# A change to a kernel

A Trainium2 kernel in Tile for eight cores. Each change is traced through the code before it is run; then its result is given, and at the end why.

## The inputs

From the reference program:

~~~python
kernel_name = 'mk_macaron_d1_jaxref_r8_b293f8'
~~~

The reference program's inputs, by name, type and shape, before any split over the cores:

~~~text
L0_attn_x: bfloat16 [2, 2048, 128]
L0_attn_rope_cos: bfloat16 [508, 4]
L0_attn_rope_sin: bfloat16 [508, 4]
L0_attn_wq: bfloat16 [128, 128]
L0_attn_wk: bfloat16 [128, 128]
L0_attn_wv: bfloat16 [128, 128]
L0_attn_wo: bfloat16 [128, 128]
L0_attn_q_norm_w: bfloat16 [8]
L0_attn_k_norm_w: bfloat16 [8]
L0_ffn_gate_w: bfloat16 [8, 128]
L0_ffn_w_gate: bfloat16 [8, 128, 176]
L0_ffn_w_up: bfloat16 [8, 128, 176]
L0_ffn_w_down: bfloat16 [8, 176, 128]
L0_ffn_sw_gate: bfloat16 [128, 176]
L0_ffn_sw_up: bfloat16 [128, 176]
L0_ffn_sw_down: bfloat16 [176, 128]
L0_ffn_shared_gate_w: bfloat16 [1, 128]
~~~

## The kernel

This version passes the check below.

~~~python
import math
import numpy as np
import ml_dtypes
import concourse.tile as tile
import concourse.bass as bass
from concourse import mybir
A = mybir.ActivationFunctionType
O = mybir.AluOpType
AX = mybir.AxisListType
BF = mybir.dt.bfloat16
F16 = mybir.dt.float16
F32 = mybir.dt.float32
I32 = mybir.dt.int32
GROUPS = [list(range(8))]
NCH = 13
SHIFT = 50.0
BG = 1.8
def input_shard_spec():
    return {}
def _selector():
    s = np.zeros((9, NCH * 128), np.float32)
    for i in range(1584):
        s[i // 176, i] = 1.0
    return s.astype(ml_dtypes.bfloat16)
def _rope_pad():
    t = np.zeros((64, 8), np.float32)
    t[:, 0:4] = 1.0
    return t.astype(ml_dtypes.bfloat16)
class Kern:
    def __init__(self, tc, ins, outs, cp, wp, pp):
        self.tc, self.nc, self.ins, self.out = tc, tc.nc, ins, outs[0]
        self.cp, self.wp, self.pp = cp, wp, pp
    def ps(self, tag, shape, dt, name):
        return self.pp.tile(shape, dt, name=name, tag=tag, bufs=3 if tag == "S" else 1)
    def identity(self):
        nc, cp = self.nc, self.cp
        ones = self.ones = cp.tile([128, 128], F32, name="ones")
        nc.gpsimd.memset(ones[:], 1.0)
        self.mhalf = cp.tile([128, 64], F32, name="mhalf")
        nc.gpsimd.memset(self.mhalf[:], -0.5)
        warm = cp.tile([128, 1], F32, name="warm")
        nc.scalar.activation(warm[:], ones[:, 0:1], A.Silu)
        self.id32 = cp.tile([128, 128], F32, name="id32")
        nc.gpsimd.affine_select(out=self.id32[:], in_=ones[:], compare_op=O.is_equal, fill=0.0, base=0,
                                pattern=[[-1, 128]], channel_multiplier=1)
        self.id16 = cp.tile([128, 128], F16, name="id16")
        nc.gpsimd.tensor_copy(self.id16[:], self.id32[:])
        self.idb = cp.tile([128, 128], BF, name="idb")
        nc.gpsimd.tensor_copy(self.idb[:], self.id32[:])
    def consts(self):
        nc, cp, ins = self.nc, self.cp, self.ins
        with self.tc.high_priority():
            self.identity()
        self.x0 = []
        warm = self.pewarm = cp.tile([128, 512], BF, name="pe_warm")
        nc.vector.memset(warm[:], 0.0)
        pw = self.ps("S", [128, 2, 512], F32, "pe_warm_out")
        for _ in range(16):
            nc.tensor.matmul(pw[:, 0, :], warm[:, 0:128], warm[:], start=True, stop=True)
        pid = nc.sync.partition_id()
        for h in range(2):
            xb = cp.tile([128, 2, 128], BF, name=f"xb{h}")
            x = ins["L0_attn_x"]
            nc.sync.dma_start(out=xb[0:64, 0, :], in_=x[h, bass.ds(pid * 64, 64), :])
            nc.sync.dma_start(out=xb[64:128, 0, :], in_=x[h, bass.ds(pid * 64 + 1536, 64), :])
            nc.sync.dma_start(out=xb[:, 1, :], in_=x[h, bass.ds(pid * 128 + 512, 128), :])
            self.x0.append(xb)
        gw = self.gw = cp.tile([9, 128], BF, name="gw")
        nc.scalar.dma_start(out=gw[0:8, :], in_=ins["L0_ffn_gate_w"][:, :])
        nc.scalar.dma_start(out=gw[8:9, :], in_=ins["L0_ffn_shared_gate_w"][:, :])
        self.wg = cp.tile([128, NCH * 128], BF, name="wg")
        self.wu = cp.tile([128, NCH * 128], BF, name="wu")
        for w, a, b in ((self.wg, "L0_ffn_w_gate", "L0_ffn_sw_gate"), (self.wu, "L0_ffn_w_up", "L0_ffn_sw_up")):
            eng = nc.scalar if w is self.wg else nc.sync
            eng.dma_start(out=w[:, 0:1408].rearrange("p (e i) -> p e i", e=8), in_=ins[a].rearrange("e h i -> h e i"))
            eng.dma_start(out=w[:, 1408:1584], in_=ins[b][:, :])
        self.sel = cp.tile([128, NCH * 128], BF, name="sel")
        nc.vector.memset(self.sel[:], 0.0)
        selt = self.nc.inline_tensor(_selector(), name="selt")
        nc.gpsimd.dma_start(out=self.sel[0:9, :], in_=selt[:, :])
        self.wd = cp.tile([128, NCH, 128], BF, name="wd")
        nc.sync.dma_start(out=self.wd[:, 0:11, :], in_=ins["L0_ffn_w_down"].rearrange("e i h -> (e i) h").rearrange("(c p) h -> p c h", p=128))
        nc.scalar.dma_start(out=self.wd[:, 11, :], in_=ins["L0_ffn_sw_down"][0:128, :])
        nc.scalar.dma_start(out=self.wd[0:48, 12, :], in_=ins["L0_ffn_sw_down"][128:176, :])
        wraw = self.wraw = cp.tile([128, 4, 128], BF, name="wraw")
        for i, n in enumerate(("wq", "wk", "wv", "wo")):
            (nc.sync if i % 2 else nc.scalar).dma_start(out=wraw[:, i, :], in_=ins["L0_attn_" + n][:, :])
        nw = cp.tile([128, 2, 8], BF, name="nw")
        for i, n in enumerate(("q_norm_w", "k_norm_w")):
            nc.gpsimd.dma_start(out=nw[:, i, :], in_=ins["L0_attn_" + n][:].unsqueeze(0).broadcast_to([128, 8]))
        dram = self.nc.dram_tensor("rope_tab", [512, 8], BF)
        padt = self.nc.inline_tensor(_rope_pad(), name="rope_pad")
        nc.gpsimd.dma_start(out=dram[0:4, :], in_=padt[0:4, :])
        nc.gpsimd.dma_start(out=dram[4:512, 0:4], in_=ins["L0_attn_rope_cos"][:, :])
        nc.gpsimd.dma_start(out=dram[4:512, 4:8], in_=ins["L0_attn_rope_sin"][:, :])
        pidg = nc.gpsimd.partition_id()
        rb = cp.tile([128, 8], BF, name="rb")
        nc.gpsimd.dma_start(out=rb[0:64, :], in_=padt[:, :])
        nc.gpsimd.dma_start(out=rb[64:128, :], in_=dram[bass.ds(pidg * 64, 64), :])
        self.cos = cp.tile([128, 8], F32, name="cos")
        self.sin = cp.tile([128, 8], F32, name="sin")
        c4 = self.cos[:].rearrange("p (d two) -> p d two", two=2)
        s4 = self.sin[:].rearrange("p (d two) -> p d two", two=2)
        for i in range(2):
            nc.gpsimd.tensor_copy(c4[:, :, i], rb[:, 0:4])
        nc.gpsimd.tensor_scalar(s4[:, :, 0], rb[:, 4:8], -1.0, None, op0=O.mult)
        nc.gpsimd.tensor_copy(s4[:, :, 1], rb[:, 4:8])
        self.wqk = cp.tile([128, 2, 16, 8], F32, name="wqk")
        nc.gpsimd.tensor_scalar(self.wqk[:, 0], nw[:, 0:1, :].broadcast_to([128, 16, 8]), 1.0 / math.sqrt(8.0), None, op0=O.mult)
        nc.gpsimd.tensor_copy(self.wqk[:, 1], nw[:, 1:2, :].broadcast_to([128, 16, 8]))
        self.wcos = cp.tile([128, 2, 16, 8], F32, name="wcos")
        self.wsin = cp.tile([128, 2, 16, 8], F32, name="wsin")
        for a in range(2):
            nc.gpsimd.tensor_tensor(self.wcos[:, a], self.wqk[:, a], self.cos[:].unsqueeze(1).broadcast_to([128, 16, 8]), op=O.mult)
            for i in range(2):
                nc.gpsimd.tensor_tensor(self.wsin[:, a, :, i::2], self.wqk[:, a, :, 1 - i::2], self.sin[:, i::2].unsqueeze(1).broadcast_to([128, 16, 4]), op=O.mult)
        self.qtok, self.ktok, self.vown, self.kall, self.vall, self.kown = [], [], [], [], [], []
        for h in range(2):
            q = cp.tile([128, 2, 4, 4, 32], F16, name=f"qtok{h}")
            k = cp.tile([128, 2, 2, 4, 32], F16, name=f"ktok{h}")
            v = cp.tile([128, 2, 16, 9], F16, name=f"vown{h}")
            nc.gpsimd.memset(q[:], 0.0)
            nc.gpsimd.memset(k[:], 0.0)
            nc.gpsimd.memset(k[:, :, :, :, 16], 1.0)
            nc.gpsimd.memset(v[:, :, :, 8], 1.0)
            self.qtok.append(q)
            self.ktok.append(k)
            self.vown.append(v)
            self.kown.append(cp.tile([128, 2, 256], F16, name=f"kown{h}"))
            self.kall.append(cp.tile([128, 8, 2, 256], F16, name=f"kall{h}"))
            self.vall.append(cp.tile([128, 8, 2 * 16 * 9], F16, name=f"vall{h}"))
        self.cTs = [cp.tile([128, 256], F16, name=f"cT{i}") for i in range(2)]
        self.qz = [cp.tile([128, 4, 4, 64], F16, name=f"qz{i}") for i in range(2)]
        for z in self.cTs + self.qz:
            nc.gpsimd.memset(z[:], 0.0)
        self.nc_ = 0
        self.hold = self.tail = False
        self.gwT = None
    def prep_gate(self):
        nc, cp, gw = self.nc, self.cp, self.gw
        pt = self.ps("pv", [128, 9], BF, "pt_gw")
        nc.tensor.transpose(pt[:], gw[:], self.idb[0:9, 0:9])
        self.gwT = cp.tile([128, 9], BF, name="gwT")
        nc.vector.tensor_copy(self.gwT[:, 0:8], pt[:, 0:8])
        nc.vector.tensor_scalar(self.gwT[:, 8:9], pt[:, 8:9], 0.5, None, op0=O.mult)
    def prep_weights(self):
        nc, cp, wraw = self.nc, self.cp, self.wraw
        pw = self.ps("pv", [128, 4, 128], BF, "pt_w")
        for i in range(4):
            nc.tensor.transpose(pw[:, i, :], wraw[:, i, :], self.idb[:])
        self.wqkvo = cp.tile([128, 512], BF, name="wqkvo")
        nc.vector.tensor_copy(self.wqkvo[:], pw[:].rearrange("p a b -> p (a b)"))
    def rsqrt(self, x, scale, eps, n, pre, power=False, pool=True):
        nc, wp = self.nc, self.wp
        v = wp.tile([128, n], F32, name=pre + "_rv", tag=f"rs_v{n}", bufs=2)
        nc.vector.tensor_scalar(v[:], x, scale, eps, op0=O.mult, op1=O.add)
        y = wp.tile([128, n], F32, name=pre + "_rs", tag=f"rs_y{n}", bufs=2)
        if power:
            nc.gpsimd.tensor_tensor(y[:], v[:], self.mhalf[:, 0:n], op=O.pow)
            return y
        sh = wp.tile([128, n], I32, name=pre + "_sh", tag=f"rs_sh{n}", bufs=2)
        nc.vector.tensor_scalar(sh[:], v[:].bitcast(I32), 1, None, op0=O.logical_shift_right)
        nc.vector.tensor_scalar(y[:].bitcast(I32), sh[:], -1.0, float(0x5F3759DF), op0=O.mult, op1=O.add)
        t = wp.tile([128, n], F32, name=pre + "_t", tag=f"rs_t{n}", bufs=2)
        if n > 2 and pool:
            g = nc.gpsimd
            for _ in range(2):
                g.tensor_tensor(t[:], y[:], y[:], op=O.mult)
                g.tensor_tensor(t[:], t[:], v[:], op=O.mult)
                g.tensor_scalar(t[:], t[:], -0.5, 1.5, op0=O.mult, op1=O.add)
                g.tensor_tensor(y[:], y[:], t[:], op=O.mult)
            return y
        for _ in range(2):
            nc.vector.tensor_tensor(t[:], y[:], y[:], op=O.mult)
            nc.vector.scalar_tensor_tensor(t[:], v[:], -0.5, t[:], op0=O.mult, op1=O.mult)
            nc.vector.scalar_tensor_tensor(y[:], t[:], 1.5, y[:], op0=O.add, op1=O.mult)
        return y
    def ln_steps(self, x, pre, split, res):
        nc, wp = self.nc, self.wp
        g = nc.gpsimd
        st = wp.tile([128, 2, 6], F32, name=pre + "_st", tag="ln_st", bufs=2)
        mv = wp.tile([128, 2, 2], F32, name=pre + "_mv", tag="ln_mv", bufs=2)
        for j in range(2):
            nc.vector.bn_stats(st[:, j, :], x[:, j, :])
        yield 0.5
        for j in range(2):
            nc.vector.bn_aggr(mv[:, j, :], st[:, j, :])
        rs = self.rsqrt(mv[:, :, 1], 1.0, 1e-5, 2, pre, True)
        yield 1.0
        hi = wp.tile([128, 2, 128], F16, name=pre + "_hi", tag="ln_hi", bufs=2)
        if not split:
            for j in range(2):
                nc.vector.tensor_scalar(hi[:, j, :], x[:, j, :], mv[:, j, 0:1], rs[:, j:j + 1], op0=O.subtract, op1=O.mult)
            res.append((hi, None))
            yield 0.5
            return
        xn = wp.tile([128, 2, 128], F32, name=pre + "_xn", tag="ln_xn", bufs=2)
        for j in range(2):
            nc.vector.tensor_scalar(xn[:, j, :], x[:, j, :], mv[:, j, 0:1], rs[:, j:j + 1], op0=O.subtract, op1=O.mult)
        yield 0.5
        nc.vector.tensor_copy(hi[:], xn[:])
        lo = wp.tile([128, 2, 128], F16, name=pre + "_lo", tag="ln_lo", bufs=2)
        g.tensor_tensor(lo[:], xn[:], hi[:], op=O.subtract)
        res.append((hi, lo))
        yield 1.0
    def gating(self, lg, pre, bg, tag="m"):
        nc, wp = self.nc, self.wp
        e = nc.gpsimd if bg else nc.vector
        t8 = wp.tile([128, 2, 8], F32, name=pre + "_t8", tag="f_t8", bufs=2)
        for j in range(2):
            nc.vector.max(t8[:, j, :], lg[:, j, 0:8])
        yield 0.4
        nb = wp.tile([128, 2], F32, name=pre + "_nb", tag="f_nb", bufs=2)
        e.tensor_tensor(nb[:], t8[:, :, 0], t8[:, :, 1], op=O.add)
        e.tensor_scalar(nb[:], nb[:], -0.5, None, op0=O.mult)
        e.memset(t8[:, :, 2:8], 3.0e38)
        yield 0.7 * bg
        rp = wp.tile([128, 2, 8], F32, name=pre + "_rp", tag="f_rp", bufs=2)
        for j in range(2):
            nc.vector.match_replace(rp[:, j, :], t8[:, j, :], lg[:, j, 0:8], -3.0e38)
        mk = wp.tile([128, 2, 9], F32, name=pre + "_mk", tag="f_mk", bufs=2)
        e.memset(mk[:], 1.0)
        nc.vector.tensor_tensor(mk[:, :, 0:8], rp[:], lg[:, :, 0:8], op=O.not_equal)
        th = wp.tile([128, 2, 9], F32, name=pre + "_th", tag="f_th", bufs=2)
        for j in range(2):
            nc.scalar.activation(th[:, j, 0:8], lg[:, j, 0:8], A.Tanh, bias=nb[:, j:j + 1], scale=1.0)
        nc.scalar.activation(th[:, :, 8], lg[:, :, 8], A.Tanh)
        yield 2.0 * bg
        yield 2.0 * bg
        c = wp.tile([128, 2, 9], F16, name=pre + "_c", tag="f_c", bufs=2)
        nc.vector.scalar_tensor_tensor(c[:], th[:], 1.0, mk[:], op0=O.add, op1=O.mult)
        yield 0.5
        pc = self.ps(tag, [9, 256], F16, pre + "_pc")
        for j in range(2):
            nc.tensor.transpose(pc[:, j * 128:(j + 1) * 128], c[:, j, :], self.id16[:])
        self.cT = self.cTs[self.nc_ % 2]
        self.nc_ += 1
        nc.vector.tensor_copy(self.cT[0:9, :], pc[:])
        yield 0.5
    def spread(self, cT, pre):
        nc = self.nc
        d = nc.dram_tensor(pre + "_cd", [9, 256], F16)
        nc.sync.dma_start(out=d[:, :], in_=cT[0:9, :])
        cb = self.cp.tile([128, NCH, 256], F16, name=pre + "_cb")
        for e in range(9):
            a, end = 176 * e, 176 * e + 176
            while a < end:
                n = min(end, (a // 128 + 1) * 128) - a
                nc.sync.dma_start(out=cb[a % 128:a % 128 + n, a // 128, :], in_=d[e:e + 1, :].broadcast_to([n, 256]))
                a += n
        return cb
    def ffn_bg(self, x, y, pre):
        bg = True
        nc, wp = self.nc, self.wp
        res = []
        yield from self.ln_steps(x, pre, True, res)
        hi, lo = res[0]
        pt = self.ps("m", [128, 4, 128], F16, pre + "_pt")
        for j in range(2):
            nc.tensor.transpose(pt[:, j, :], hi[:, j, :], self.id16[:])
        xT = wp.tile([128, 4, 128], F16, name=pre + "_xT", tag="f_xT", bufs=2)
        for j in range(2):
            nc.tensor.transpose(pt[:, 2 + j, :], lo[:, j, :], self.id16[:])
        nc.vector.tensor_copy(xT[:], pt[:])
        xhT = xT[:, 0:2, :].rearrange("p a b -> p (a b)")
        yield 0.4
        pl = self.ps("m", [128, 2, 16], F32, pre + "_pl")
        for j in range(2):
            nc.tensor.matmul(pl[:, j, 0:9], xT[:, j, :], self.gwT[:], start=True, stop=False)
            nc.tensor.matmul(pl[:, j, 0:9], xT[:, 2 + j, :], self.gwT[:], start=False, stop=True)
        lg = wp.tile([128, 2, 9], F32, name=pre + "_lg", tag="f_lg", bufs=2)
        nc.vector.tensor_copy(lg[:], pl[:, :, 0:9])
        yield 0.3
        yield from self.gating(lg, pre, bg)
        cT = self.cT
        hh = wp.tile([128, NCH, 256], F16, name=pre + "_h", tag="f_h", bufs=2)
        cb = self.spread(cT, pre)
        for c0 in range(0, NCH, 2):
            n = min(2, NCH - c0)
            rows = 128 if n == 2 else 48
            def mm(w, rhs, name):
                if self.tail:
                    p = self.ps("S", [128, 2, 512], F32, f"{pre}_{name}{c0}")[:, 0, :]
                    for i in range(n):
                        cc = c0 + i
                        nc.tensor.matmul(p[0:rows, i * 256:(i + 1) * 256], w[:, cc * 128:cc * 128 + rows], rhs, start=True, stop=True)
                    return p[0:rows, 0:n * 256]
                p = self.ps("m", [128, 512], F32, f"{pre}_{name}{c0}")
                for i in (*range(n), 0):
                    cc = c0 + i
                    nc.tensor.matmul(p[0:rows, i * 256:(i + 1) * 256], w[:, cc * 128:cc * 128 + rows], rhs, start=True, stop=True)
                return p[0:rows, 0:n * 256]
            def tl(name):
                return wp.tile([128, 512], F16, name=f"{pre}_{name}{c0}", tag="f_" + name, bufs=2)[0:rows, 0:n * 256]
            hv = hh[0:rows, c0:c0 + n, :].rearrange("p a b -> p (a b)")
            sg = tl("sgb")
            G = mm(self.wg, xhT, "g")
            if self.tail:
                nc.scalar.activation(sg, G, A.Silu)
                yield 0
                U = mm(self.wu, xhT, "u")
                nc.vector.tensor_tensor(hv, U, sg, op=O.mult)
                yield 0
                continue
            th = tl("th")
            nc.scalar.activation(th, G, A.Tanh, scale=0.5)
            nc.vector.scalar_tensor_tensor(sg, th, 1.0, G, op0=O.add, op1=O.mult)
            yield 1.6
            U = mm(self.wu, xhT, "u")
            nc.vector.scalar_tensor_tensor(hv, U, 0.5, sg, op0=O.mult, op1=O.mult)
            yield 1.5
        for c0 in range(0, NCH, 4):
            m = min(4, NCH - c0)
            rows = 128 if m == 4 else 48
            hv = hh[0:rows, c0:c0 + m, :]
            nc.vector.tensor_tensor(hv, hv, cb[0:rows, c0:c0 + m, :], op=O.mult)
            yield 0.3
        po = self.ps("pv" if self.tail else "m", [128, 2, 128], F32, pre + "_po")
        self.hold = True
        for j in range(2):
            for cc in range(NCH):
                rows = 128 if cc < 12 else 48
                nc.tensor.matmul(po[:, j, :], hh[0:rows, cc, j * 128:(j + 1) * 128], self.wd[0:rows, cc, :], start=(cc == 0), stop=(cc == NCH - 1))
                if cc in (4, 9) or (cc == NCH - 1 and not j):
                    yield 0.5 * bg
        nc.vector.scalar_tensor_tensor(y, po[:], 0.25, x[:], op0=O.mult, op1=O.add)
        self.hold = False
        yield 0.4
    def ffn_fg(self, x, y, pre, power=True, late=False):
        nc, wp, V = self.nc, self.wp, self.nc.vector
        st = wp.tile([128, 2, 6], F32, name=pre + "_st", tag="ln_st", bufs=2)
        mv = wp.tile([128, 2, 2], F32, name=pre + "_mv", tag="ln_mv", bufs=2)
        for j in range(2):
            V.bn_stats(st[:, j, :], x[:, j, :])
        for j in range(2):
            V.bn_aggr(mv[:, j, :], st[:, j, :])
        rs = self.rsqrt(mv[:, :, 1], 1.0, 1e-5, 2, pre, power)
        yield
        if self.gwT is None:
            self.prep_gate()
        hi = wp.tile([128, 2, 128], F16, name=pre + "_hi", tag="ln_hi", bufs=2)
        for j in range(2):
            V.tensor_scalar(hi[:, j, :], x[:, j, :], mv[:, j, 0:1], rs[:, j:j + 1], op0=O.subtract, op1=O.mult)
        yield
        pt = self.ps("S" if late else "m", [128, 4, 128], F16, pre + "_pt")
        xT = wp.tile([128, 4, 128], F16, name=pre + "_xT", tag="f_xT", bufs=2)
        for j in range(2):
            nc.tensor.transpose(pt[:, j, :], hi[:, j, :], self.id16[:])
        V.tensor_copy(xT[:, 0:2], pt[:, 0:2])
        xhT = xT[:, 0:2, :].rearrange("p a b -> p (a b)")
        hh = wp.tile([128, NCH, 256], F16, name=pre + "_h", tag="f_h", bufs=2)
        G, S, C = {}, {}, {}
        def span(p):
            n = 2 if p < 6 else 1
            return 2 * p, n, 128 if n == 2 else 48
        def issue(p):
            c0, n, rows = span(p)
            gu = G[p] = self.ps("S", [128, 2, 512], F32, f"{pre}_gu{p}")
            for a, w in ((0, self.wg), (1, self.wu)):
                for i in range(n):
                    cc = c0 + i
                    nc.tensor.matmul(gu[0:rows, a, i * 256:(i + 1) * 256], w[:, cc * 128:cc * 128 + rows], xhT, start=True, stop=True)
            S[p] = wp.tile([128, 512], F16, name=f"{pre}_sg{p}", tag="f_sg", bufs=4)
            nc.scalar.activation(S[p][0:rows, 0:n * 256], gu[0:rows, 0, 0:n * 256], A.Silu)
        def mult(p):
            c0, n, rows = span(p)
            hv = hh[0:rows, c0:c0 + n, :].rearrange("p a b -> p (a b)")
            V.tensor_tensor(hv, G[p][0:rows, 1, 0:n * 256], S[p][0:rows, 0:n * 256], op=O.mult)
        def spread(c0):
            m = min(4, NCH - c0)
            rows = 128 if m == 4 else 48
            cs = wp.tile([128, 4, 256], F16, name=f"{pre}_cs{c0}", tag="f_cs", bufs=2)
            CB = self.ps("S", [128, 2, 512], F32, f"{pre}_cb{c0}")
            cv = CB[:].rearrange("p a b -> p (a b)")
            for i in range(m):
                cc = c0 + i
                nc.tensor.matmul(cv[0:rows, i * 256:(i + 1) * 256], self.sel[:, cc * 128:cc * 128 + rows], self.cT[:], start=True, stop=True)
            C[c0] = cs[0:rows, 0:m].rearrange("p a b -> p (a b)")
            nc.scalar.copy(C[c0], cv[0:rows, 0:m * 256])
        def weigh(c0):
            m = min(4, NCH - c0)
            rows = 128 if m == 4 else 48
            hv = hh[0:rows, c0:c0 + m, :].rearrange("p a b -> p (a b)")
            V.tensor_tensor(hv, hv, C[c0], op=O.mult)
        def down(c0):
            for j in range(2):
                for cc in range(c0, min(c0 + 4, NCH)):
                    rows = 128 if cc < 12 else 48
                    nc.tensor.matmul(po[j][:, 0:128], hh[0:rows, cc, j * 128:(j + 1) * 128], self.wd[0:rows, cc, :], start=(cc == 0), stop=(cc == NCH - 1))
        def low():
            xn = wp.tile([128, 2, 128], F32, name=pre + "_xn", tag="ln_xn", bufs=2)
            for j in range(2):
                V.tensor_scalar(xn[:, j, :], x[:, j, :], mv[:, j, 0:1], rs[:, j:j + 1], op0=O.subtract, op1=O.mult)
            lo = wp.tile([128, 2, 128], F16, name=pre + "_lo", tag="ln_lo", bufs=2)
            V.tensor_tensor(lo[:], xn[:], hi[:], op=O.subtract)
            return lo
        def logits(lo, pt):
            for j in range(2):
                nc.tensor.transpose(pt[:, 2 + j, :], lo[:, j, :], self.id16[:])
            V.tensor_copy(xT[:, 2:4], pt[:, 2:4])
            pl = self.ps("m", [128, 2, 16], F32, pre + "_pl")
            for j in range(2):
                nc.tensor.matmul(pl[:, j, 0:9], xT[:, j, :], self.gwT[:], start=True, stop=False)
                nc.tensor.matmul(pl[:, j, 0:9], xT[:, 2 + j, :], self.gwT[:], start=False, stop=True)
            lg = wp.tile([128, 2, 9], F32, name=pre + "_lg", tag="f_lg", bufs=2)
            return lg, pl
        def rest():
            lo = low()
            yield 1.2
            lg, pl = logits(lo, self.ps("m", [128, 4, 128], F16, pre + "_pt2"))
            yield 0.7
            V.tensor_copy(lg[:], pl[:, :, 0:9])
            yield 0.3
            yield from self.gating(lg, pre, True)
            C["cb"] = self.spread(self.cT, pre)
        def rest2():
            cb = C["cb"]
            for c0 in range(0, NCH, 4):
                m = min(4, NCH - c0)
                rows = 128 if m == 4 else 48
                hv = hh[0:rows, c0:c0 + m, :]
                V.tensor_tensor(hv, hv, cb[0:rows, c0:c0 + m, :], op=O.mult)
                yield 0.4
            po = self.ps("m", [128, 2, 128], F32, pre + "_po")
            self.hold = True
            for j in range(2):
                for cc in range(NCH):
                    rows = 128 if cc < 12 else 48
                    nc.tensor.matmul(po[:, j, :], hh[0:rows, cc, j * 128:(j + 1) * 128], self.wd[0:rows, cc, :], start=(cc == 0), stop=(cc == NCH - 1))
                    if cc in (4, 9) or (cc == NCH - 1 and not j):
                        yield 0.5
            V.scalar_tensor_tensor(y[:], po[:], 0.25, x[:], op0=O.mult, op1=O.add)
            self.hold = False
            yield 0.4
        yield
        if late:
            self.rest, self.rest2 = rest, rest2
            for p in range(3):
                issue(p)
                yield
            for p in range(7):
                mult(p)
                if p < 4:
                    issue(p + 3)
                yield
            return
        for p in range(3):
            issue(p)
        lo = low()
        mult(0)
        lg, pl = logits(lo, pt)
        mult(1)
        issue(3)
        V.tensor_copy(lg[:], pl[:, :, 0:9])
        yield
        g = self.gating(lg, pre, False)
        next(g)
        mult(2)
        issue(4)
        next(g)
        next(g)
        mult(3)
        issue(5)
        next(g)
        yield
        mult(4)
        next(g)
        run(g)
        spread(0)
        mult(5)
        issue(6)
        yield
        po = [self.ps(t, [128, 512], F32, f"{pre}_po{t}") for t in ("m", "pv")]
        weigh(0)
        spread(4)
        mult(6)
        down(0)
        weigh(4)
        yield
        spread(8)
        down(4)
        spread(12)
        weigh(8)
        down(8)
        weigh(12)
        yield
        down(12)
        for j in range(2):
            V.scalar_tensor_tensor(y[:, j], po[j][:, 0:128], 0.25, x[:, j, :], op0=O.mult, op1=O.add)
        yield
    def qkv(self, x, h, bg):
        nc, wp, e = self.nc, self.wp, self.nc.vector
        pre = f"a{h}"
        if bg:
            res = []
            yield from self.ln_steps(x, pre, False, res)
            hi = res[0][0]
        else:
            st = wp.tile([128, 2, 6], F32, name=pre + "_st", tag="ln_st", bufs=2)
            mv = wp.tile([128, 2, 2], F32, name=pre + "_mv", tag="ln_mv", bufs=2)
            for j in range(2):
                e.bn_stats(st[:, j, :], x[:, j, :])
            for j in range(2):
                e.bn_aggr(mv[:, j, :], st[:, j, :])
            rs = self.rsqrt(mv[:, :, 1], 1.0, 1e-5, 2, pre, True)
            yield
            hi = wp.tile([128, 2, 128], F16, name=pre + "_hi", tag="ln_hi", bufs=2)
            for j in range(2):
                e.tensor_scalar(hi[:, j, :], x[:, j, :], mv[:, j, 0:1], rs[:, j:j + 1], op0=O.subtract, op1=O.mult)
        pt = self.ps("m", [128, 2, 128], F16, pre + "_pt")
        for j in range(2):
            nc.tensor.transpose(pt[:, j, :], hi[:, j, :], self.id16[:])
        xT = wp.tile([128, 2, 128], F16, name=pre + "_xT", tag="a_xT", bufs=2)
        nc.vector.tensor_copy(xT[:], pt[:])
        yield 0.7
        raw = wp.tile([128, 2, 384], F32, name=pre + "_raw", tag="a_raw", bufs=1)
        sq = wp.tile([128, 2, 256], F32, name=pre + "_sq", tag="a_sq", bufs=1)
        if bg:
            for j in range(2):
                p = self.ps("m", [128, 512], F32, f"{pre}_qkv{j}")
                nc.tensor.matmul(p[:, 0:384], xT[:, j, :], self.wqkvo[:, 0:384], start=True, stop=True)
                nc.vector.tensor_copy(raw[:, j], p[:, 0:384])
                yield 1.2
            nc.gpsimd.tensor_copy(self.vown[h][:, :, :, 0:8], raw[:, :, 256:384].rearrange("p j (h d) -> p j h d", d=8))
            nc.vector.tensor_tensor(sq[:], raw[:, :, 0:256], raw[:, :, 0:256], op=O.mult)
            yield 0.6
        else:
            ps = [self.ps("m", [128, 512], F32, pre + "_qkv0"), self.ps("pv", [128, 512], F32, pre + "_qkv1")]
            for j in range(2):
                nc.tensor.matmul(ps[j][:, 0:384], xT[:, j, :], self.wqkvo[:, 0:384], start=True, stop=True)
            for j in range(2):
                nc.scalar.activation(sq[:, j, :], ps[j][:, 0:256], A.Square)
            for j in range(2):
                nc.scalar.copy(raw[:, j, 0:256], ps[j][:, 0:256])
            for j in range(2):
                nc.scalar.copy(self.vown[h][:, j, :, 0:8], ps[j][:, 256:384].rearrange("p (h d) -> p h d", d=8))
            yield
        v5 = "p (t g s) d -> p t g (s d)"
        ss = wp.tile([128, 2, 2, 16], F32, name=pre + "_ss", tag="a_ss", bufs=2)
        for a in range(2):
            nc.vector.tensor_reduce(ss[:, a], sq[:, :, 128 * a:128 * a + 128].rearrange("p j (h d) -> p j h d", d=8), axis=AX.X, op=O.add)
        rs2 = self.rsqrt(ss[:].rearrange("p a j h -> p (a j h)"), 0.125, 1e-6, 64, pre, False, bg)
        for _ in range(3 if bg else 1):
            yield 1.6
        for a in (1, 0):
            p = f"{pre}{a}"
            rs = rs2[:, 32 * a:32 * a + 32]
            qn = wp.tile([128, 32, 8], F32, name=p + "_qn", tag="a_qn", bufs=2)
            src = raw[:, :, 128 * a:128 * a + 128].rearrange("p j (h d) -> p j h d", d=8)
            e.tensor_tensor(qn[:].rearrange("p (j h) d -> p j h d", j=2), src, rs.rearrange("p (j h) -> p j h", j=2).unsqueeze(3).broadcast_to([128, 2, 16, 8]), op=O.mult)
            t1 = wp.tile([128, 16, 8], F32, name=p + "_t1", tag="a_t1", bufs=2)
            t2 = wp.tile([128, 16, 8], F32, name=p + "_t2", tag="a_t2", bufs=2)
            e.tensor_tensor(t1[:], qn[:, 0:16], self.wcos[:, a], op=O.mult)
            for i in range(2):
                e.tensor_tensor(t2[:, :, i::2], qn[:, 0:16, 1 - i::2], self.wsin[:, a, :, i::2], op=O.mult)
            t1v, t2v = t1[:].rearrange(v5, t=2, g=4), t2[:].rearrange(v5, t=2, g=4)
            if a:
                e.tensor_tensor(self.ktok[h][:, 0, :, :, 0:16], t1v, t2v, op=O.add)
                e.tensor_tensor(self.ktok[h][:, 1, :, :, 0:16], qn[:, 16:32].rearrange(v5, t=2, g=4), self.wqk[:, 1].rearrange(v5, t=2, g=4), op=O.mult)
                pk = self.ps("m", [128, 2, 256], F16, pre + "_pk")
                for t in range(2):
                    for j in range(2):
                        nc.tensor.transpose(pk[:, t, j * 128:(j + 1) * 128], self.ktok[h][:, j, t].rearrange("p g c -> p (g c)"), self.id16[:])
                nc.vector.tensor_copy(self.kown[h][:], pk[:])
                self.exchange(h)
            else:
                w = self.wqk[:, 0].rearrange(v5, t=2, g=4)
                q1 = qn[:, 16:32].rearrange(v5, t=2, g=4)
                for hg in range(4):
                    t, s = divmod(hg, 2)
                    sl = slice(8 * s, 8 * s + 8)
                    e.tensor_tensor(self.qtok[h][:, 0, hg, :, sl], t1v[:, t, :, sl], t2v[:, t, :, sl], op=O.add)
                    nc.gpsimd.tensor_tensor(self.qtok[h][:, 1, hg, :, sl], q1[:, t, :, sl], w[:, t, :, sl], op=O.mult)
            yield 1.2
        yield 1.6
    def qT(self, h, hg, name, pool, tag):
        nc = self.nc
        pq = self.ps("m", [128, 256], F16, f"{name}_pq")
        for j in range(2):
            nc.tensor.transpose(pq[:, j * 128:(j + 1) * 128], self.qtok[h][:, j, hg].rearrange("p g c -> p (g c)"), self.id16[:])
        t = pool.tile([128, 256], F16, name=name, tag=tag, bufs=8)
        nc.vector.tensor_copy(t[:], pq[:])
        return t
    def exchange(self, h):
        with self.tc.collective(replica_groups=GROUPS, shared_outs=[self.kall[h][:], self.vall[h][:]], sems=2) as cc:
            sk, sv = cc.sems
            n = cc.remote_dma_broadcast_einops(self.kall[h][:].rearrange("p r t k -> p r (t k)"), self.kown[h][:].rearrange("p t k -> p (t k)"), remote_sem=sk, repeat="R p f -> S p R f")
            m = cc.remote_dma_broadcast_einops(self.vall[h][:], self.vown[h][:].rearrange("p j h d -> p (j h d)"), remote_sem=sv, repeat="R p f -> S p R f")
            cc.wait_inc(sk, n, acquire=[self.kall[h][:]])
            cc.wait_inc(sv, m, acquire=[self.vall[h][:]])
    def max_hg(self, h, hg):
        nc = self.nc
        t = hg // 2
        first = not (h or hg)
        qz = self.qz[self.nz % 2]
        self.nz += 1
        if first:
            q0 = self.ps("m", [128, 256], F16, f"q0{h}{hg}_pq")
            for j in range(2):
                nc.tensor.transpose(q0[:, j * 128:(j + 1) * 128], self.qtok[h][:, j, hg].rearrange("p g c -> p (g c)"), self.id16[:])
        else:
            q0 = self.qT(h, hg, f"q0{h}{hg}", self.wp, "q0")
        for g in range(4):
            sl = slice(32 * g, 32 * g + 32)
            cp = (nc.scalar.copy if g % 2 else nc.vector.tensor_copy) if first else nc.gpsimd.tensor_copy
            cp(qz[sl, :, g, :], q0[sl, :].rearrange("p (k c) -> p k c", k=4))
        yield 1.2
        m8 = self.wp.tile([128, 4, 2], F32, name=f"m8{h}{hg}", tag="m8", bufs=3)
        blk = lambda k, p: qz[:, k, 2 * p:2 * p + 2, :].rearrange("p a b -> p (a b)")
        pm = None
        for p in range(2):
            if first:
                pm = pm or self.ps("S", [128, 2, 512], F32, f"pm{h}{hg}")
                o = pm[:, p, :]
            else:
                o = self.ps("m", [128, 512], F32, f"pm{h}{hg}{p}")[:]
            nc.tensor.matmul(o, blk(1, p), self.kall[h][:, :, t, 64:128], start=True, stop=True)
            if not first:
                nc.tensor.matmul(o, blk(1, p), self.kall[h][:, :, t, 64:128], start=True, stop=True)
            nc.vector.reduce_max(m8[:, 0, p:p + 1], o, axis=AX.X)
            if not first:
                yield 1.5
        if first:
            pn = self.ps("S", [128, 2, 512], F32, f"pn{h}{hg}")[:, 0, 0:384].rearrange("p (a b) -> p a b", a=6)
        else:
            pn = self.ps("m", [128, 6, 64], F32, f"pn{h}{hg}")[:]
        ks = self.kall[h][:, 0, t, 64:128]
        for i, k in enumerate((3, 0, 2)):
            for p in range(2):
                nc.tensor.matmul(pn[:, 2 * i + p, :], blk(k, p), ks, start=True, stop=True)
        nc.vector.tensor_reduce(m8[:, 1:4].rearrange("p a b -> p (a b)"), pn, axis=AX.X, op=O.max)
        yield 1.2
        e = nc.vector if first else nc.gpsimd
        q = self.qtok[h]
        for u in range(2):
            for half in range(2):
                e.tensor_scalar(q[64 * half:64 * half + 64, :, hg, u::2, 16], m8[64 * u:64 * u + 64, 2 - 2 * half:4 - 2 * half, :],
                                -1.0, -SHIFT, op0=O.mult, op1=O.add)
        if not first:
            yield 1.6
        self.qt[h, hg] = self.qT(h, hg, f"qT{h}{hg}", self.wp, "qT")
        yield 0.35
    def finish_hg(self, h, hg):
        nc, wp = self.nc, self.wp
        t, s = divmod(hg, 2)
        ot = wp.tile([128, 256], F32, name=f"ot{h}{hg}", tag="t_ot", bufs=2)
        nc.vector.tensor_copy(ot[:], self.pv[:])
        yield 0.35
        pot = self.ps("m", [128, 2, 4, 32], F32, f"pot{h}{hg}")
        for j in range(2):
            nc.tensor.transpose(pot[:, j].rearrange("p g c -> p (g c)"), ot[:, j * 128:(j + 1) * 128], self.id32[:])
        rl = self.rl[:, h, hg]
        nc.vector.reciprocal(rl, pot[:, :, :, 8])
        nc.vector.tensor_tensor(self.at[h][:, :, t, :, s, :], pot[:, :, :, 0:8], rl.unsqueeze(3).broadcast_to([128, 2, 4, 8]), op=O.mult)
        yield 0.5
    def project(self, h):
        nc, wp = self.nc, self.wp
        pa = self.ps("m", [128, 2, 128], F16, f"pa{h}")
        for j in range(2):
            nc.tensor.transpose(pa[:, j, :], self.at[h][:, j].rearrange("p t g s d -> p (t g s d)"), self.id16[:])
        aT = wp.tile([128, 2, 128], F16, name=f"aT{h}", tag="t_aT", bufs=2)
        nc.vector.tensor_copy(aT[:], pa[:])
        yield 0.4
        pw = self.ps("m", [128, 2, 128], F32, f"pw{h}")
        for j in range(2):
            nc.tensor.matmul(pw[:, j, :], aT[:, j, :], self.wqkvo[:, 384:512], start=True, stop=True)
        nc.vector.tensor_tensor(self.x2[h][:], pw[:], self.x1[h][:], op=O.add)
        yield 0.4
    def scores(self, h, hg, r):
        nc = self.nc
        t = hg // 2
        qT = self.qt[h, hg]
        S = [self.ps("S", [128, 2, 512], F32, f"S{h}{hg}{r}{sp}") for sp in range(2)]
        for j in range(2):
            for g in range(4):
                nc.tensor.matmul(S[g // 2][:, g % 2, j * 256:(j + 1) * 256], self.kall[h][32 * g:32 * g + 32, r, t, j * 128:(j + 1) * 128],
                                 qT[32 * g:32 * g + 32, :], start=True, stop=True, tile_position=(32 * g, 0))
        return S
    def exps(self, h, hg, r, S):
        P = []
        for sp in range(2):
            p = self.wp.tile([128, 2, 512], BF, name=f"P{h}{hg}{r}{sp}", tag="P", bufs=6)
            self.nc.scalar.activation(p[:], S[sp][:], A.Exp)
            P.append(p)
        return P
    def values(self, h, hg, r, P):
        t, s = divmod(hg, 2)
        v = self.vall[h][:, r, :].rearrange("p (j h d) -> p j h d", j=2, d=9)
        for j in range(2):
            for g in range(4):
                self.nc.tensor.matmul(self.pv[32 * g:32 * g + 9, :], v[:, j, 8 * t + 2 * g + s, :], P[g // 2][:, g % 2, j * 256:(j + 1) * 256],
                                      start=(r == 0 and j == 0), stop=(r == 7 and j == 1), tile_position=(0, 32 * g))
    def attention(self, bg):
        seq = [(h, hg, r) for h in range(2) for hg in range(4) for r in range(8)]
        S = self.scores(*seq[0])
        prev, left = None, 0.0
        for i, (h, hg, r) in enumerate(seq):
            left = min(left + BG, BG)
            P = self.exps(h, hg, r, S)
            if i + 1 < len(seq):
                n = seq[i + 1]
                while (n[0], n[1]) not in self.qt:
                    next(bg)
                S = self.scores(*n)
            fin = prev is not None and prev[2] == 7
            if left > 0 and not fin:
                left -= next(bg, 9.0)
            if prev is not None:
                self.values(*prev)
                if fin:
                    while self.hold:
                        next(bg)
                    run(self.finish_hg(prev[0], prev[1]))
                    self.finished.add(prev[0:2])
                    left = 0.0
            prev = (h, hg, r, P)
            while left >= 0.6:
                left -= next(bg, 9.0)
        self.values(*prev)
        while self.hold:
            next(bg)
        run(self.finish_hg(1, 3))
    def attention_exact(self, h):
        nc, wp = self.nc, self.wp
        for hg in range(4):
            nc.vector.memset(self.qtok[h][:, :, hg, :, 16], 0.0)
            q0 = self.qT(h, hg, f"qX{h}{hg}", wp, "q0")
            em = wp.tile([128, 2, 2, 4], F32, name=f"em{h}{hg}", tag="em", bufs=2)
            for g in range(4):
                for j in range(2):
                    for p in range(2):
                        pm = self.ps("S", [128, 2, 512], F32, f"em{h}{hg}{g}{j}{p}")
                        for i in range(2):
                            r0 = 4 * p + 2 * i
                            nc.tensor.matmul(pm[:, i, :], q0[32 * g:32 * g + 32, 128 * j:128 * j + 128],
                                             self.kall[h][32 * g:32 * g + 32, r0:r0 + 2, hg // 2, :], start=True, stop=True, tile_position=(32 * g, 0))
                        nc.vector.reduce_max(em[:, p, j, g:g + 1], pm[:].rearrange("p a b -> p (a b)"), axis=AX.X)
            nc.vector.tensor_tensor(em[:, 0], em[:, 0], em[:, 1], op=O.max)
            nc.vector.tensor_scalar(self.qtok[h][:, :, hg, :, 16], em[:, 0], -1.0, None, op0=O.mult)
            self.qt[h, hg] = self.qT(h, hg, f"qE{h}{hg}", self.wp, "qT")
            for r in range(8):
                self.values(h, hg, r, self.exps(h, hg, r, self.scores(h, hg, r)))
            for _ in self.finish_hg(h, hg):
                pass
    def check(self):
        nc, cp = self.nc, self.cp
        rl = self.rl[:].rearrange("p a b c d -> p (a b c d)")
        ok = cp.tile([128, 64], F32, name="ok")
        nc.vector.tensor_scalar(ok[:], rl, 1.0e-36, None, op0=O.is_ge)
        nc.vector.scalar_tensor_tensor(ok[:], rl, 1.0e25, ok[:], op0=O.is_le, op1=O.mult)
        cnt = cp.tile([128, 1], F32, name="okc")
        nc.vector.reduce_sum(cnt[:], ok[:], axis=AX.X)
        pc = self.ps("m", [1, 1], F32, "okp")
        nc.tensor.matmul(pc[:], cnt[:], self.ones[:, 0:1], start=True, stop=True)
        bad = cp.tile([1, 1], I32, name="bad")
        nc.vector.tensor_scalar(bad[:], pc[:], -1.0, 8192.0, op0=O.mult, op1=O.add)
        return nc.values_load(bad[0:1, 0:1], min_val=0, max_val=8192)
    def chain(self, *gens):
        for g in gens:
            yield from g
    def output(self):
        nc = self.nc
        ya = self.cp.tile([128, 8, 512], BF, name="yall")
        with self.tc.collective(replica_groups=GROUPS, shared_outs=[ya[:]], sems=1) as cc:
            (s,) = cc.sems
            n = cc.remote_dma_broadcast_einops(ya[:], self.y[:].rearrange("p h j c -> p (h j c)"), remote_sem=s, repeat="R p f -> S p R f")
            cc.wait_inc(s, n, acquire=[ya[:]])
        yv = ya[:].rearrange("p r (h j c) -> p r h j c", h=2, j=2)
        for h in range(2):
            o = self.out[h]
            (nc.sync, nc.scalar)[h].dma_start(out=o[512:1536].rearrange("(r p) c -> p r c", p=128), in_=yv[:, :, h, 1, :])
            (nc.scalar, nc.sync)[h].dma_start(out=o[0:512].rearrange("(r p) c -> p r c", p=64), in_=yv[0:64, :, h, 0, :])
            nc.gpsimd.dma_start(out=o[1536:2048].rearrange("(r p) c -> p r c", p=64), in_=yv[64:128, :, h, 0, :])
def run(g):
    for _ in g:
        pass
def kernel(tc, ins, outs):
    with tc.sbuf_pool(name="cp", bufs=1) as cp, tc.sbuf_pool(name="wp", bufs=2) as wp, tc.psum_pool(name="pp", bufs=1) as pp:
        k = Kern(tc, ins, outs, cp, wp, pp)
        k.qt, k.nz, k.finished = {}, 0, set()
        k.at = [cp.tile([128, 2, 2, 4, 2, 8], F16, name=f"at{h}") for h in range(2)]
        k.x1 = [cp.tile([128, 2, 128], F32, name=f"x1{h}") for h in range(2)]
        k.x2 = [cp.tile([128, 2, 128], F32, name=f"x2{h}") for h in range(2)]
        k.y = cp.tile([128, 2, 2, 128], BF, name="yb")
        k.rl = cp.tile([128, 2, 4, 2, 4], F32, name="rl")
        k.consts()
        E = mybir.EngineType
        def work():
            yield from k.max_hg(0, 1)
            yield from k.rest()
            yield from k.max_hg(0, 2)
            yield from k.rest2()
            yield from k.qkv(k.x1[1], 1, True)
            yield from k.max_hg(0, 3)
            for hg in range(4):
                yield from k.max_hg(1, hg)
            while (0, 3) not in k.finished:
                yield 9.0
            yield from k.project(0)
            yield from k.ffn_bg(k.x2[0], k.y[:, 0], "f20")
        def adv(g, n=1):
            for _ in range(n):
                next(g, None)
        nc = tc.nc
        bg = work()
        with tc.manual_schedule(engines={E.PE, E.Activation, E.DVE}):
            run(k.ffn_fg(k.x0[0], k.x1[0], "f10", False))
            qa = k.qkv(k.x1[0], 0, False)
            fb = k.ffn_fg(k.x0[1], k.x1[1], "f11", True, True)
            adv(qa)
            k.prep_weights()
            adv(fb)
            adv(qa)
            adv(fb)
            adv(qa)
            adv(fb, 4)
            adv(qa)
            adv(qa)
            run(qa)
            gm = k.max_hg(0, 0)
            adv(gm)
            run(fb)
            ex = wp.tile([128, 1], F32, name="exp_set")
            nc.scalar.activation(ex[:], k.id32[:, 0:1], A.Exp)
            run(gm)
            k.pv = k.ps("pv", [128, 256], F32, "pv")
            nc.vector.memset(k.pv[:], 0.0)
            k.attention(bg)
            k.tail = True
            run(k.project(1))
            ft = k.ffn_fg(k.x2[1], k.y[:, 1], "f21")
            for _ in range(5):
                adv(ft)
                adv(bg, 2)
            run(bg)
            bad = k.check()
            run(ft)
        with tc.If(bad != 0):
            for h in range(2):
                k.pv = k.ps("pv", [128, 256], F32, f"pvx{h}")
                nc.vector.memset(k.pv[:], 0.0)
                k.attention_exact(h)
                run(k.project(h))
                run(k.ffn_fg(k.x2[h], k.y[:, h], f"g2{h}"))
        k.output()
~~~

## The check

Each version is built for the chip and then run in the instruction-level simulator with its race detector on. The run must end, and the outputs must be finite and agree with the reference within bounds. A version can fail by a data race, a semaphore race, a deadlock, NaN or inf, wrong values, a read of memory that it has not written, or a refusal by the build. The simulator fills memory that was never written with NaN and refuses most reads of bytes that still belong to an earlier tile. Tile gives a tile its slot at its first write; tiles of one tag take their slots in the order in which the code first writes them, while other ready work may be reordered; a deadlock over slots is found when the kernel is built.

## Change 1, to the kernel above

~~~diff
--- before.py
+++ after.py
@@ -408,9 +408,8 @@
             lo = low()
             yield 1.2
             lg, pl = logits(lo, self.ps("m", [128, 4, 128], F16, pre + "_pt2"))
-            yield 0.7
             V.tensor_copy(lg[:], pl[:, :, 0:9])
-            yield 0.3
+            yield 0.8
             yield from self.gating(lg, pre, True)
             C["cb"] = self.spread(self.cT, pre)
         def rest2():
@@ -785,19 +784,32 @@
         k.rl = cp.tile([128, 2, 4, 2, 4], F32, name="rl")
         k.consts()
         E = mybir.EngineType
-        def work():
-            yield from k.max_hg(0, 1)
+        def merge(first, second):
+            gens = [first, second]
+            while gens:
+                g = gens[0]
+                c = next(g, None)
+                if c is None:
+                    gens.remove(g)
+                    continue
+                yield c
+                if not k.hold:
+                    gens.reverse()
+        def batch1():
             yield from k.rest()
-            yield from k.max_hg(0, 2)
             yield from k.rest2()
             yield from k.qkv(k.x1[1], 1, True)
-            yield from k.max_hg(0, 3)
-            for hg in range(4):
-                yield from k.max_hg(1, hg)
+        def maxes(h, hgs):
+            for hg in hgs:
+                yield from k.max_hg(h, hg)
+        def batch0():
             while (0, 3) not in k.finished:
-                yield 9.0
+                yield 0.05
             yield from k.project(0)
             yield from k.ffn_bg(k.x2[0], k.y[:, 0], "f20")
+        def work():
+            yield from merge(maxes(0, (1, 2, 3)), batch1())
+            yield from merge(maxes(1, range(4)), batch0())
         def adv(g, n=1):
             for _ in range(n):
                 next(g, None)
~~~

### Trace

**1. Hunks.**
- `rest()`: the yield between `logits` and `V.tensor_copy(lg[:], pl[:, :, 0:9])` goes, and 0.8 is yielded after the copy. Touches `pl`, PSUM tag "m" (bufs=1).
- `merge`: a new generator that alternates two generators and stays on one while `k.hold` is set.
- `batch1`, `maxes`, `batch0`, `work`: `max_hg(0, 1..3)` interleaves with rest, rest2 and qkv(1). `max_hg(1, 0..3)` interleaves with project(0) and `ffn_bg`. The idle yield is 0.05 instead of 9.0. Touches tags "m", "q0", "qT", "m8", and `qz`, `qt`, `qtok`, `kall`.

**2. Merge mechanics.** `c = next(g, None)`; None means exhausted. Does any background generator yield a bare None and get dropped halfway? `max_hg` yields 1.2, 1.5, 1.5, 1.2, 1.6, 0.35. `gating` yields 0.4, 0.7, 2, 2, 0.5, 0.5. `rest2` yields 0.4, 0.5, 0.4. `qkv` has its bare yields only under `else` of `if bg`. `ffn_bg` yields numbers, 0 in the tail, and 0 is not None. `project` yields 0.4. No generator is lost, and `gens.remove(g)` followed by `continue` leaves the other as `gens[0]`.

**3. Tag "m", one slot, PE/ACT/DVE in written order.** Can one generator leave an "m" tile live over a yield while the other writes a new one? That would put a write waiting for a release that stands later on the same queues.
- `max_hg`: `qT` transposes and copies without a yield. `pm` is followed by `reduce_max` before `yield 1.5`, and `pn` by `tensor_reduce` before `yield 1.2`.
- `rest`: pt2 is copied inside `logits`. `pl` formerly lived over `yield 0.7`, but now the copy follows directly.
- `gating`: `pc`, two transposes, then the copy to `cT`, no yield inside.
- `qkv` (bg): `pt`, each `p` and `pk` are all read before the next yield.
- `project`: `pa` and `pw` are read before their yields.
- `ffn_bg`: `pt`, `pl`, and every G and U are consumed before the yield.

What is left is `po`.

**4. `po` across yields.** rest2 writes `self.hold = True`, then yields at cc 4, 9, 12 (j=0) and 4, 9 (j=1). After each, merge resumes, finds `k.hold` true, and does not reverse, so the next step is rest2 again. After `scalar_tensor_tensor`, hold is False, 0.4 is yielded and only then does merge swap. `finish_hg` also uses "m", but `while self.hold: next(bg)` drains first. `ffn_bg` has the same shape. This suspicion ends at `if not k.hold: gens.reverse()`.

**5. Other rings.** "qT" has 8 slots for 8 tiles (0,0)..(1,3). "q0" has 8 slots, used by `max_hg` alone. "m8" has 3, one live at a time. `qz[self.nz % 2]` alternates inside one sequential generator. `ln_mv`, `rs_y2` and `ln_hi` of f11 are read by `low()`; the next allocations of those tags are in qkv(1), after rest in batch1. - `ln_mv`, `rs_y2` and `ln_hi` of f11 are read by `low()`; the next allocations of those tags are in qkv(1), after rest in batch1. `cT` is taken right after `gating`, and `nc_` advances f10, f11, f20, f21 as before. "f_th" is shared by gating and `tl("th")`, but inside one generator these are sequential. No ring gains an overlapping user.

**6. Data order.** Does `max_hg(1, 0)` read `qtok[1]` and `kall[1]` before they are produced? The second merge starts only when both generators of the first are exhausted, so qkv(1) and `exchange(1)` are written. qkv(1) reads `x1[1]` after rest2 writes it. During the first merge `max_hg` touches `qtok[0]` and `kall[0]`, and qkv touches `qtok[1]`, which is disjoint. `C["cb"]` is set at the end of rest, before rest2. `k.rest` is looked up lazily, after the late `ffn_fg` assigned it.

**7. Trace-time loops.** i=7: `while (0,1) not in self.qt: next(bg)` alternates until the sixth step of max_hg(0,1) sets it. First merge cost: maxes 3 × 7.35 = 22.05; rest 1.2+0.8+6.1 = 8.1; rest2 1.6+2.5+0.4 = 4.5; qkv 14.5; total 49.15. At 1.8 per non-finishing trip this is about 27 trips plus 3 finishing trips, near i=30. i=31: (1,0) is needed and (0,3) is not finished; batch0 yields 0.05 and merge swaps, so each second `next` advances max_hg(1,0), and the loop ends. i=32: `finished.add((0,3))`, then batch0 goes on. If only the 0.05 yields remained, `while left >= 0.6` would still fall to its end. No endless loop.

**8. State at the end of attention.** `ffn_fg` f21 holds `pt` ("m") over its third yield, and `adv(bg, 2)` runs there. Could the background then take "m"? After i=32 the remaining cost is 22.05 + project 0.8 + ln 3.0 + 0.7 + gating 6.1 + pairs 21.7 + 4.1, about 58.5. Trips 33..63 less 40, 48 and 56 are 28 × 1.8 = 50.4, less small remainders. Roughly 8 to 12 is left, all within the pair loop or later. The last "m" user outside the pairs and `po` is gating, ending at 10.6 of batch0's 36.4, and (1,3) is forced by i=55. With `k.tail = True`, `mm` takes "S", and `po` takes "pv". The margin is over 10 cost units.

**9. "S" and "pv" in the tail.** "S" has 3 slots. At its fourth step f21 issues three, after the background's G was already read by Silu. At its yields two are live, so one background tile fits. "pv" was last read by finish_hg(1,3) before the background's `po`, and f21's own pair of `po` comes after `run(bg)`. A `po` put in "m" before the tail is drained by the last `while self.hold`. This closes.

**10. Cross-core and Pool.** `exchange(1)` moves only relative to max instructions; its `acquire` waits are unchanged, and every core runs the same order. Pool copies to `qz` are tile accesses with dependencies tracked. No operand, shape or buffer size changes.

**11. Weighing.** No fault was found. The riskiest access is max_hg's "m" tile between rest2's `po` matmuls; it is closed by `if not k.hold: gens.reverse()`. The `pl` overlap is closed by moving the copy before the yield. The remaining uncertainty is the estimated position of the background at the tail. The forecast is a pass.

Verdict before the run: it passes the check (chance of passing: 90 in 100).

### Result

The version passed the check.

## Why change 1 passed

A near version deadlocked:

~~~text
concourse.bass_interp.DeadlockException: Deadlock detected!
Tile pm011_709 (needed by I-710, InstMatmult from kernel.py::617) is waiting for a slot of tag 'm' of pool 'pp' (bufs=1); all of that tag's slots are held by f11_pl_695.
If the tiles on a line above must be live at the same time, raise bufs= for their tag or give some of them another tag.
Core 0, ins I-711, InstMatmult from kernel.py::619 deadlocked waiting for instruction I-710, InstMatmult from kernel.py::617 to start in instruction I-711
Core 0, ins I-712, InstTensorReduce from kernel.py::620 deadlocked waiting for instruction I-711, InstMatmult from kernel.py::619 to complete in instruction I-712
[cut]
~~~

From that version to this one:

~~~diff
--- before.py
+++ after.py
@@ -409,7 +409,6 @@
             yield 1.2
             lg, pl = logits(lo, self.ps("m", [128, 4, 128], F16, pre + "_pt2"))
-            yield 0.7
             V.tensor_copy(lg[:], pl[:, :, 0:9])
-            yield 0.3
+            yield 0.8
             yield from self.gating(lg, pre, True)
             C["cb"] = self.spread(self.cT, pre)
@@ -806,5 +805,5 @@
         def batch0():
             while (0, 3) not in k.finished:
-                yield 0.7
+                yield 0.05
             yield from k.project(0)
             yield from k.ffn_bg(k.x2[0], k.y[:, 0], "f20")
~~~

The easiest place to break was tag "m" (one slot) once `merge` could switch generators at any yield. `self.ps` gives "m" `bufs=1`, and inside `manual_schedule` PE and DVE keep written order. A tile of that tag still unread at a switch therefore has its reader queued behind the other generator's instructions.

The line that holds it is `V.tensor_copy(lg[:], pl[:, :, 0:9])`, now directly after `logits(...)` with `yield 0.8` behind it. The near version had `yield 0.7` between them. Counted from the start of `merge`:
- The second step of `rest` wrote `pl` and yielded.
- The third step of `max_hg(0, 1)` then wrote `pm011`.

The message names exactly this: `pm011_709` waits for "m", held by `f11_pl_695`. The two matmuls I-710 and I-711 wait, and so does I-712, the `reduce_max`. The copy that would free `pl` belongs to the third step of `rest`, which is written after that step of `max_hg`, so on DVE it stands behind I-712. The slot rule comes from the message and `bufs=1`.

In the starting kernel the same yield was harmless: `work()` ran `rest` to its end before the next `max_hg`, and by the yield costs `pl` was copied around i=5, before the first `finish_hg` at i=8 could take "m". The one "m" tile of the background generators that still crosses yields, `po`, is kept by `if not k.hold: gens.reverse()` and by `while self.hold` before `finish_hg`. The change from 0.7 to 0.05 bears only on pacing.

On a chip. No chip run of this version is shown, and a pass in the simulator leaves that open.

The trace in hindsight. The forecast was right; step 3 decided it, with step 4 for `po`. Its costs (7.35, 8.1, 4.5, 14.5, 49.15, 36.4) recount correctly.

Step 5 is false in "used by `max_hg` alone": `attention_exact` also takes "q0", for the `qX` tiles. It is also false in "8 tiles (0,0)..(1,3)": the same function writes eight more in "qT", the `qE` tiles, inside `tc.If`.

Step 9 is false in "At its fourth step f21 issues three": it issues four, `issue(p)` for 0 to 2 and then `issue(3)`. Two are still live at the yield, as claimed.

Step 10 is false in "moves only relative to max instructions": about 38 cost units of background work stood before `exchange(1)` in the starting kernel and about 45 stand before it now, so it also moves relative to the foreground's `scores`, `exps` and `values`. The waits declared by `acquire` make this harmless.

Step 8's "Roughly 8 to 12 is left" is an estimate that leaves out forced `next(bg)` calls. The pass settles that no deadlock over slots arises in the tail.

To carry over. When generators that were run one after another are interleaved under a fixed schedule, check for every yield that no tile of a one-slot tag is written before it and last read after it while the other generator writes a new one of that tag, unless a flag such as `hold` stops the switch.
